# A change to a kernel

A Trainium2 kernel in Tile. Each change is traced through the code before it is run; then its result is given, and at the end why.

## The inputs

The reference program's inputs, by name, type and shape:

~~~text
L0_attn_x: float32 [2, 1024, 512]
L0_attn_ln_gamma: float32 [512]
L0_attn_ln_beta: float32 [512]
L0_attn_W_in: float32 [512, 8]
L0_attn_b_in: float32 [8]
L0_attn_decay_logit: float32 [8]
L0_attn_W_out: float32 [8, 512]
L0_attn_b_out: float32 [512]
L0_attn_D_skip: float32 [512]
L0_attn_W_down: float32 [512, 8]
L0_attn_b_down: float32 [8]
L0_attn_W_up: float32 [8, 512]
L0_attn_b_up: float32 [512]
L0_ffn_W1: float32 [2048, 512]
L0_ffn_W2: float32 [512, 2048]
L0_ffn_W3: float32 [2048, 512]
L1_attn_W_qkv: float32 [1536, 512]
L1_attn_b_qkv: float32 [1536]
L1_attn_W_out: float32 [512, 512]
L1_attn_b_out: float32 [512]
L1_ffn_w_gate: float32 [512, 2048]
L1_ffn_w_up: float32 [512, 2048]
L1_ffn_w_down: float32 [2048, 512]
~~~

## The kernel

This version passes the check below. Parts that the changes do not touch are left out, as marked.

~~~python
import math
from contextlib import ExitStack
import concourse.bass as bass
import concourse.tile as tile
from concourse import mybir
from concourse.masks import make_identity
from concourse._compat import with_exitstack
F32 = mybir.dt.float32
BF16 = mybir.dt.bfloat16
AF = mybir.ActivationFunctionType
ALU = mybir.AluOpType
PSUM = bass.MemoryType.PSUM
P = 128
B, S, D = 2, 1024, 512
N = B * S
TT = 512
NTT = N // TT
NJ = TT // P
KC = D // P
HID = 2048
G = 4
GW = HID // G
NC = HID // P
R = 8
NH, HD = 16, 32
HG = NH * HD // P
QT = S // P
EPS = 1e-5
MASKED = -1e30
@with_exitstack
def two_layers(ctx: ExitStack, tc: tile.TileContext, t: dict, out: bass.AP):
    nc = tc.nc
    cst = ctx.enter_context(tc.tile_pool(name="cst", bufs=1))
# ... lines 34 to 39 stand in the diff
    def ps_wide(name):
        nonlocal wides
        wides += 1
        return ps_pair(name, wides % 3)
    def ps_bank(name, which):
        return ps.tile([P, 512], F32, tag=f"bank{which}", name=name)
    def ps_tr(name):
        return ps_wide(name)[:, 0, :].rearrange("p (k c) -> p k c", c=P)
    x1 = {}
    def load_x(i):
        x1[i] = res.tile([P, NJ, D], F32, tag=f"x1_{i}", name=f"x1_{i}")
# ... lines 51 to 56 stand in the diff
    bqk = cst.tile([P, 2 * HG], F32, name="bqk")
    bo = cst.tile([P, D], F32, name="bo_bc")
    mhalf = cst.tile([P, 4], F32, name="mhalf")
    nc.gpsimd.memset(mhalf, -0.5)
    def rstd(dst, var, name):
        n = var.shape[1]
        ve = sm.tile([P, 4], F32, tag="ve", name=f"ve_{name}")
        nc.vector.tensor_scalar_add(ve[:, :n], var, EPS)
        nc.gpsimd.tensor_tensor(dst, ve[:, :n], mhalf[:, :n], ALU.pow)
    def statistics(mv, rs, src, n, name):
        st = sm.tile([P, 4, 6], F32, tag="st", name=f"st_{name}")
        for j in range(n):
# ... lines 69 to 84 stand in the diff
            nc.tensor.transpose(pt[:, k, :], src[:, k * P : (k + 1) * P], ident)
        d = dst[:, :, j * P : (j + 1) * P]
        if act:
            nc.scalar.copy(d, pt)
        else:
            nc.vector.tensor_copy(d, pt)
    def combine_x(pool, x, y, name):
# ... lines 92 to 102 stand in the diff
        ]
        nc.gpsimd.tensor_add(s[0], w2[:, :, :2, :], w2[:, :, 2:, :])
        nc.gpsimd.tensor_sub(s[1], s[0], w1[:, :, :2, :])
        nc.gpsimd.tensor_sub(s[2], w1[:, :, :2, :], w2[:, :, :2, :])
        nc.gpsimd.tensor_sub(s[3], w1[:, :, 2:, :], s[1])
        return s
    def products(pair, a, x, start=False, stop=False):
        for m in range(2):
            for k in range(2):
                nc.tensor.matmul(
# ... lines 113 to 155 stand in the diff
        wqk[hg] = res.tile([P, KC, 2, P], F32, tag="wqk", name=f"wqk_{hg}", bufs=2)
        for m in range(2):
            nc.sync.dma_start(
                out=wqk[hg][:, :, m, :],
                in_=t["WqkvT"][:, m * D + hg * P : m * D + (hg + 1) * P].rearrange(
# ... lines 161 to 163 left out
    with tc.tile_pool(name="a", bufs=1) as a:
        NU = NC // 2
        w13 = {}
        def load_w13(m):
            pool, tag, bufs = (res, "wqk", 2) if m % 5 in (2, 3) else (a, "w13", 3)
# ... lines 169 to 180 stand in the diff
        for q in range(4):
# ... lines 182 to 200 stand in the diff
            return [ps_bank(f"{name}_{n}", n) for n in range(2)]
        turn = 0
        def one_bank(name):
            nonlocal turn
            turn += 1
            return ps_bank(name, turn % 2)
        had = ident
        step = 1
        while step < P:
            nxt = a.tile([P, P], F32, tag="had", name=f"had{step}", bufs=2)
            v0 = had.rearrange("p (n two h) -> p n two h", two=2, h=step)
            v1 = nxt.rearrange("p (n two h) -> p n two h", two=2, h=step)
            nc.gpsimd.tensor_add(v1[:, :, 0, :], v0[:, :, 0, :], v0[:, :, 1, :])
# ... lines 214 to 244 stand in the diff
        )
# ... lines 246 to 256 stand in the diff
            nc.gpsimd.tensor_copy(b_wide, bcol.unsqueeze(2).to_broadcast([P, KC, P]))
            ones = a.tile([P, P], F32, name="ones_a")
            nc.gpsimd.memset(ones, 1.0)
            pw, pc = two_banks("prep")
            for k in range(KC):
                nc.tensor.transpose(
                    pw[:, k * P : (k + 1) * P], wo_aug[:, k * P : (k + 1) * P], ident
# ... lines 264 to 270 left out
            for k in range(KC):
                nc.tensor.matmul(
                    pc[:, 2 * R : 3 * R], ones, wa[:, k, :], start=(k == 0), stop=(k == KC - 1)
                )
            for k in range(KC):
                nc.tensor.matmul(
                    pc[:, 3 * R : 4 * R], wo_t[:, k, :], wa[:, k, :],
                    start=(k == 0), stop=(k == KC - 1),
                )
# ... lines 280 to 301 stand in the diff
                nc.vector.tensor_mul(s2[i], s2[i], rs0[i])
                rstd(s2[i], s2[i], f"s{i}")
        def to_rank(i, n):
            pu = one_bank(f"pu_{n}_{i}")
            for j in range(NJ):
                nc.tensor.transpose(pu[:, j * P : (j + 1) * P], by_rank[:, j, :], ident)
            sb = row(f"u_{i}") if n == 0 else a.tile(
                [P, TT], F32, tag="rank", name=f"rank_{i}", bufs=2
# ... lines 310 to 314 left out
        def branch_in(i):
            pp = one_bank(f"pp_{i}").rearrange("p (j e) -> p j e", e=P)
            for j in range(NJ):
                for k in range(KC):
                    nc.tensor.matmul(
                        pp[:, j, : 3 * R], xt0[i][:, k, j * P : (j + 1) * P], wp[:, k, :],
                        start=(k == 0), stop=(k == KC - 1),
                    )
            low[i] = sm.tile([P, NJ, 3 * R], F32, tag="low", name=f"low_{i}")
            nc.scalar.copy(low[i], pp[:, :, : 3 * R])
        def branch_scan(i):
            v = by_rank.rearrange("p j (r e) -> p j r e", e=32)
            for j in range(NJ):
                nc.vector.scalar_tensor_tensor(
                    v[:, j, :, :R], spread(low[i][:, j, :R]), s2[i][:, j : j + 1],
                    spread(c_io[:, :R]), ALU.mult, ALU.add,
                )
            u = to_rank(i, 0)
            ht[i] = a.tile([P, TT], F32, tag="ht", name=f"ht_{i}", bufs=2)
            first = (i * TT) % S == 0
            nc.vector.tensor_tensor_scan(
# ... lines 336 to 394 stand in the diff
            up = i in hf_t and (i, half) not in joined
            if up:
                joined.add((i, half))
            banks = two_banks(f"acc_{n}_{i}_{half}")
            for bank, j in zip(banks, js):
# ... lines 400 to 404 left out
            if up:
                for bank, j in zip(banks, js):
                    rows = slice(32 * j, 32 * j + R + 1)
# ... lines 408 to 411 left out
            for bank, j in zip(banks, js):
                r = x1[i][:, j, :]
                nc.vector.tensor_add(r, r, bank)
        joined = set()
        def some_downs(n):
            for _ in range(min(n, len(downs))):
                down(*downs.pop(0))
# ... lines 419 to 469 stand in the diff
                if m < 4 * NU:
                    load_w13(m)
# ... lines 472 to 477 stand in the diff
            (0, m): b.tile([P, S], F32, tag=f"qk{m}", name=f"qk{m}_0", bufs=3) for m in range(2)
        }
        vals = {(0, 0, 0): b.tile([P, D], F32, tag="v", name="v_0_0_0", bufs=12)}
        wv = b.tile([P, KC, D], F32, tag="wvo", name="wv")
        nc.sync.dma_start(
            out=wv, in_=t["WqkvT"][:, 2 * D :].rearrange("(k p) c -> p k c", p=P)
# ... lines 484 to 489 left out
        nc.gpsimd.affine_select(
            out=mask, in_=mask, compare_op=ALU.is_ge, fill=MASKED,
            base=0, pattern=[[-1, P]], channel_multiplier=1,
        )
        identb = b.tile([P, P], BF16, name="identb")
        nc.vector.tensor_copy(identb, ident)
        onesb = b.tile([P, P], BF16, name="onesb")
        nc.gpsimd.memset(onesb, 1.0)
        ones = b.tile([P, HD], F32, name="ones")
        nc.gpsimd.memset(ones, 1.0)
        parts3 = [b.tile([P, QT, 4, HD], BF16, name=f"parts_{i}") for i in range(2)]
# ... lines 501 to 516 stand in the diff
        def piece(name, lhs, rhs, done):
            got = []
            def part(n):
                if n == 0:
                    got.append(ps_bank(name, 1))
# ... lines 522 to 541 left out
        def values(bb, n, j):
            def done(pv):
                if (bb, n, j) not in vals:
                    vals[bb, n, j] = b.tile(
                        [P, D], F32, tag="v", name=f"v_{bb}_{n}_{j}", bufs=12
                    )
                nc.vector.tensor_add(vals[bb, n, j], pv, bv)
            return piece(
                f"pv_{bb}_{n}_{j}", lambda k: xt1[2 * bb + n][:, k, j * P : (j + 1) * P],
                lambda k: wv[:, k, :], done,
            )
        tops, negs = {}, {}
        def maxima(u, qt, c):
            q, k = qk[u, 0], qk[u, 1]
            if qt == 0:
                tops[u] = sm.tile([P, 2, QT, 4], F32, tag="tops", name=f"tops_{u}", bufs=2)
            e = min((qt + 1) * P - c * 512, 512)
            pair = [ps_wide(f"m_{u}_{qt}_{c}_{p}") for p in range(2)]
            for h in range(4):
                rows = slice(h * HD, (h + 1) * HD)
                nc.tensor.matmul(
                    pair[h // 2][:, h % 2, :e], q[rows, qt * P : (qt + 1) * P],
                    k[rows, c * 512 : c * 512 + e], start=True, stop=True,
                )
            for p in range(2):
                if c == qt // 4:
                    d = pair[p][:, :, e - P : e]
                    nc.vector.tensor_add(d, d, mask.unsqueeze(1).to_broadcast([P, 2, P]))
                nc.vector.tensor_reduce(
# ... lines 571 to 601 stand in the diff
            pair = [ps_wide(f"s_{name}_{p}") for p in range(2)]
            for h in range(4):
                rows = slice(h * HD, (h + 1) * HD)
                nc.tensor.matmul(
                    pair[h // 2][:, h % 2, s:], k[rows, kt * P : (kt + 1) * P], q[rows, cols],
                    start=True, stop=False,
                )
# ... lines 609 to 615 stand in the diff
            for p in range(2):
                if kt == 0:
                    pt = b.tile([P, 2, 512], F32, tag=f"acc{p}", name=f"acc_{name}_{p}", bufs=2)
                else:
                    pt = b.tile([P, 2, 512], F32, tag="pt", name=f"pt_{name}_{p}", bufs=5)
# ... lines 621 to 631 left out
        held, sums = {}, {}
        def gather(u, j, kt, s, pts):
            bb, hg = units[u]
# ... lines 635 to 638 left out
            last = kt == 4 * j + 3
            v = vals[bb, kt // NJ, kt % NJ][:, hg * P : (hg + 1) * P]
            for h in range(4):
                rows = slice(h * HD, (h + 1) * HD)
                nc.tensor.matmul(
                    po[rows, s:], v[:, rows], pts[h // 2][:, h % 2, s:],
# ... lines 645 to 658 stand in the diff
                    pw[rows, :], ones, sums[u, j][h // 2][:, h % 2, :],
                    start=True, stop=True, tile_position=(0, h * HD),
                )
            inv[u, j] = b.tile([P, 512], F32, tag="inv", name=f"inv_{u}_{j}", bufs=1)
            nc.scalar.copy(inv[u, j], pw)
        def divide(u, j, q):
# ... lines 665 to 672 left out
        def project_out(m):
# ... lines 674 to 676 left out
            return piece(
                f"po_{m}",
                lambda k: att[m // QT * HG + k, m // NJ % 2][:, m % NJ * P : (m % NJ + 1) * P],
                lambda k: wout[:, k, :], done,
            )
        first = [
            (u, qt, c) for u in range(len(units)) for qt in range(QT) for c in range(qt // 4 + 1)
        ]
# ... lines 685 to 696 stand in the diff
                    rest.append((lo, per * u - ahead - 1, project(u, x // 2, x % 2)))
# ... lines 698 to 711 stand in the diff
        def load_first_gu(m):
            w = first_gu[0, m] = res.tile([P, 2, KC, P], F32, tag="wqk", name=f"gu_0_{m}", bufs=2)
            nc.sync.dma_start(out=w, in_=t["gu"][m])
# ... lines 715 to 729 stand in the diff
                ready = [x for x in rest if x[0] <= n]
                if not ready:
                    return False
                x = min(ready, key=lambda x: x[1])
                rest.remove(x)
# ... lines 735 to 745 stand in the diff
                > last - n
                for last in {x[1] for x in rest}
            )
        for x in range(4):
# ... lines 750 to 775 stand in the diff
                f(*args)
    with tc.tile_pool(name="c", bufs=1, reuse_waits="tile") as c_:
        units = [(pb, g, half) for pb in range(2) for g in range(G) for half in range(2)]
        gu_w = dict(first_gu)
        def load_gu(n, m):
            pb, g, half = units[n]
# ... lines 782 to 794 left out
            hi = c_.tile([P, 2, TT], F32, tag="hi", name=f"hi_{name}")
            lo = c_.tile([P, 2, TT], F32, tag="lo", name=f"lo_{name}")
            first = c_.tile([P, 4, TT], BF16, tag="first", name=f"first_{name}")
# ... lines 798 to 826 left out
        tt = None
# ... lines 828 to 834 left out
        def some_downs(n):
            for _ in range(min(n, len(downs))):
                down(*downs.pop(0))
        for n, (pb, g, half) in enumerate(units):
# ... lines 839 to 845 stand in the diff
                load_down(0)
            if half == 0:
                h = [
                    c_.tile([P, 4, TT], F32, tag="h", name=f"h_{n}_{m}", bufs=4) for m in range(2)
                ]
            def hook(at):
                if at < 3 or half == 0 and at > 4:
# ... lines 853 to 860 stand in the diff
                load_gu(n + 2, 0)
                load_gu(n + 2, 1)
            if half == 0 and n + 2 < len(units):
                load_down(n // 2 + 1)
            if half == 1:
                for m, i in enumerate((i0, i1)):
# ... lines 867 to 883 left out
    def at_groups(rows, fill=0.0):
# ... lines 885 to 890 left out
    row = np.ones((R + 2, D), np.float32)
# ... lines 892 to 901 left out
        "decay": at_groups(v["L0_attn_decay_logit"].reshape(R, 1), -1e4),
# ... lines 903 to 907 left out
        "Wo_by": at_groups(row),
# ... lines 909 to 934 left out
~~~

## The check

Each version is built for the chip and then run in the instruction-level simulator with its race detector on. The run must end, and the outputs must be finite and agree with the reference within bounds. A version can fail by a data race, a semaphore race, a deadlock, NaN or inf, wrong values, a read of memory that it has not written, or a refusal by the build. The simulator fills memory that was never written with NaN and refuses most reads of bytes that still belong to an earlier tile. Tile gives a tile its slot at its first write; tiles of one tag take their slots in the order in which the code first writes them, while other ready work may be reordered; a deadlock over slots is found when the kernel is built.

## Change 1, to the kernel above

~~~diff
--- before.py
+++ after.py
@@ -34,6 +34,22 @@
     res = ctx.enter_context(tc.tile_pool(name="res", bufs=1))
     sm = ctx.enter_context(tc.tile_pool(name="sm", bufs=3))
     ps = ctx.enter_context(tc.tile_pool(name="ps", bufs=1, space=PSUM))
+    def mark():
+        return len(nc.cur_bb.bb.instructions)
+    def in_program_order(start):
+        engines = [e.engine for e in (nc.tensor, nc.vector, nc.scalar, nc.gpsimd)]
+        last = {}
+        for ins in nc.cur_bb.bb.instructions[start:]:
+            if ins.engine in engines:
+                if ins.engine in last:
+                    tc.add_manual_dep(
+                        ins, last[ins.engine],
+                        mybir.DependencyInfo(
+                            mybir.DependencyClass.NoSync, mybir.DependencyReason.DATA
+                        ),
+                        reason="program order",
+                    )
+                last[ins.engine] = ins.name
     wides = 0
     def ps_pair(name, which):
         return ps.tile([P, 2, 512], F32, tag=f"wide{which}", name=name)
@@ -51,6 +67,7 @@
         for j in range(NJ):
             r = i * TT + j * P
             nc.sync.dma_start(out=x1[i][:, j, :], in_=t["x"][r : r + P, :])
+    start0 = mark()
     load_x(0)
     ident = cst.tile([P, P], F32, name="ident")
     make_identity(nc, ident)
@@ -69,16 +86,12 @@
             nc.vector.bn_stats(st[:, j, :], src[:, j, :])
             nc.vector.bn_aggr(mv[:, j, :], st[:, j, :])
         rstd(rs, mv[:, :, 1], name)
-    def scaled(dst, src, mv, rs, j):
-        nc.vector.tensor_scalar(
-            dst, src, mv[:, j, 0:1], rs[:, j : j + 1], ALU.subtract, ALU.mult
+    def offsets(nm, mv, rs):
+        nc.vector.scalar_tensor_tensor(nm, mv[:, :, 0], -1.0, rs, ALU.mult, ALU.mult)
+    def scaled(dst, src, nm, rs, j):
+        nc.scalar.activation(
+            dst, src, AF.Identity, scale=rs[:, j : j + 1], bias=nm[:, j : j + 1]
         )
-    def normalize(dst, src, n, name):
-        mv = sm.tile([P, 4, 2], F32, tag="mv", name=f"mv_{name}")
-        rs = sm.tile([P, 4], F32, tag="rs", name=f"rs_{name}")
-        statistics(mv[:, :n], rs[:, :n], src, n, name)
-        for j in range(n):
-            scaled(dst[:, j, :], src[:, j, :], mv, rs, j)
     def transpose_row(dst, src, j, bank, act):
         pt = bank.rearrange("p (k c) -> p k c", c=P)
         for k in range(KC):
@@ -92,11 +105,14 @@
         tt = [
             pool.tile([P, 2, TT], F32, tag=f"t{n}", name=f"t{n}_{name}") for n in (1, 2, 4)
         ]
-        nc.vector.tensor_sub(tt[0], y[:, :2, :], x[:, :2, :])
-        nc.vector.tensor_sub(tt[1], y[:, 2:, :], tt[0])
-        nc.vector.tensor_sub(y[:, :2, :], y[:, 2:, :], y[:, :2, :])
-        nc.vector.tensor_sub(tt[2], x[:, 2:, :], tt[1])
-        return tt[0], tt[1], y[:, :2, :], tt[2]
+        tt.insert(2, y[:, :2, :])
+        def first():
+            nc.vector.tensor_sub(tt[0], y[:, :2, :], x[:, :2, :])
+            nc.vector.tensor_sub(tt[1], y[:, 2:, :], tt[0])
+        def second():
+            nc.vector.tensor_sub(tt[2], y[:, 2:, :], y[:, :2, :])
+            nc.vector.tensor_sub(tt[3], x[:, 2:, :], tt[1])
+        return tt, first, second
     def combine_w(pool, w1, w2, name):
         s = [
             pool.tile([P, 2, 2, P], F32, tag=f"s{m}", name=f"s{m}_{name}") for m in range(1, 5)
@@ -113,43 +129,47 @@
                     pair[:, m, :], a[:, m, k, :], x[:, k, :],
                     start=start and k == 0, stop=stop and k == 1, skip_group_check=True,
                 )
-    def activate(h, e, pair):
-        nc.vector.tensor_add(e, e, pair)
-        nc.scalar.activation(h, e[:, 0, :], AF.Silu)
-        nc.vector.tensor_mul(h, h, e[:, 1, :])
-    def gate_up(pool, name, w1, w2, x, y, tt, h, hook, first=False):
-        s = combine_w(pool, w1, w2, name)
+    def gate_up(pool, name, w1, w2, s, x, y, tt, h, hook, order="", first=None):
         e = [pool.tile([P, 2, TT], F32, tag=f"e{m}", name=f"e{m}_{name}") for m in range(1, 4)]
         pa, pb, pc = (ps_pair(f"p{m}_{name}", m) for m in range(3))
-        def second():
+        def gate(h, e, pair):
+            nc.vector.tensor_add(e, e, pair)
+            nc.scalar.activation(h, e[:, 0, :], AF.Silu)
+        def up(h, e):
+            nc.vector.tensor_mul(h, h, e[:, 1, :])
+        def other_half():
             products(pb, w1[:, :, 2:, :], x[:, 2:, :], start=True, stop=True)
-            activate(h(0, 0), e[0], pb)
+            gate(h(0, 0), e[0], pb)
             hook(3)
+            up(h(0, 0), e[0])
         products(pa, w1[:, :, :2, :], x[:, :2, :], start=True)
         nc.scalar.copy(e[0], pa)
         hook(0)
-        if first:
-            second()
-            tt = tt()
+        if order == "early":
+            other_half()
+            y, tt = first()
         products(pc, s[0], tt[0], start=True)
         hook(1)
         products(pa, s[1], tt[1])
         nc.scalar.copy(e[1], pa)
         hook(2)
-        if not first:
-            second()
+        if not order:
+            other_half()
         products(pa, s[2], tt[2])
         nc.scalar.copy(e[2], pa)
+        gate(h(1, 1), e[2], pc)
+        if order == "late":
+            other_half()
         hook(4)
-        activate(h(1, 1), e[2], pc)
+        up(h(1, 1), e[2])
         products(pc, s[3], y[:, 2:, :], stop=True)
-        activate(h(0, 1), e[1], pc)
+        gate(h(0, 1), e[1], pc)
         hook(5)
+        up(h(0, 1), e[1])
         products(pa, w2[:, :, 2:, :], tt[3], stop=True)
         nc.scalar.activation(h(1, 0), pa[:, 0, :], AF.Silu)
         nc.vector.tensor_mul(h(1, 0), h(1, 0), pa[:, 1, :])
         hook(6)
-        return tt
     xt0, xt1 = {}, {}
     wqk = {}
     def load_qk(hg):
@@ -169,12 +189,15 @@
             w13[m] = pool.tile([P, 2, KC, P], F32, tag=tag, name=f"w13_{m}", bufs=bufs)
             nc.sync.dma_start(out=w13[m], in_=t["W13"][m % NC])
         w2h = a.tile([P, 4, NC, P], F32, name="w2h")
-        def const(name, shape, bc=False):
+        def const(name, shape, bc=False, queue=nc.sync):
             sb = a.tile(shape, F32, name=f"{name}_sb")
-            nc.sync.dma_start(out=sb, in_=t[name].partition_broadcast(P) if bc else t[name])
+            queue.dma_start(out=sb, in_=t[name].partition_broadcast(P) if bc else t[name])
             return sb
-        gcol, bcol, dcol = (const(n, [P, KC]) for n in ("gcol", "bcol", "dcol"))
-        w_io = const("W_io", [P, KC, 2 * R])
+        gcol, dcol, w_io, dlogit = (
+            const(n, shape, queue=nc.scalar) for n, shape in (
+                ("gcol", [P, KC]), ("dcol", [P, KC]), ("W_io", [P, KC, 2 * R]), ("decay", [P, 1])
+            )
+        )
         load_w13(0)
         load_x(1)
         load_w13(1)
@@ -182,19 +205,19 @@
             nc.sync.dma_start(out=w2h[:, q], in_=t["W2q"][q])
             if q < 3:
                 load_w13(q + 2)
+        bcol = const("bcol", [P, KC])
         b_io = const("b_io", [P, 2 * R], True)
-        dlogit = const("decay", [P, 1])
         gd = const("gamma", [P, D], True)
         wo_aug, wup_aug = const("Wo_aug", [P, D]), const("Wup_aug", [P, D])
         def row(name):
             return a.tile([P, D], F32, tag="row", name=name, bufs=3)
+        factors = {}
         for name in ("dskip", "Wo_by"):
-            tmp = row(f"{name}_tmp")
+            factors[name] = row(f"{name}_tmp")
             nc.sync.dma_start(
-                out=tmp, in_=t[name].partition_broadcast(P) if name == "dskip" else t[name]
-            )
-            m = gd if name == "dskip" else wo_aug
-            nc.gpsimd.tensor_mul(m, m, tmp)
+                out=factors[name],
+                in_=t[name].partition_broadcast(P) if name == "dskip" else t[name],
+            )
         nc.sync.dma_start(out=bqk, in_=t["bqk"])
         nc.sync.dma_start(out=bo, in_=t["bo"].partition_broadcast(P))
         def two_banks(name):
@@ -214,31 +237,30 @@
             nc.gpsimd.tensor_sub(v1[:, :, 1, :], v0[:, :, 0, :], v0[:, :, 1, :])
             had = nxt
             step *= 2
-        def fwht_w2(q):
-            eng, tags = (nc.gpsimd, ("x1_2", "x1_3")) if q == 1 else (nc.vector, ("xt_2", "xt_3"))
-            bufs = [res.tile([P, NC, P], F32, tag=tag, name=f"w2{tag}_{q}") for tag in tags]
+        w2x = {}
+        def fwht_rows(q):
+            tags = ("x1_2", "x1_3") if q % 2 else ("xt_2", "xt_3")
+            w2x[q] = [res.tile([P, NC, P], F32, tag=tag, name=f"w2{tag}_{q}") for tag in tags]
             for c in range(0, NC, 4):
                 bank = one_bank(f"pw_{q}_{c}")
                 nc.tensor.matmul(bank, had, w2h[:, q, c : c + 4, :], start=True, stop=True)
                 nc.scalar.activation(
-                    bufs[0][:, c : c + 4, :].rearrange("p c d -> p (c d)"), bank,
+                    w2x[q][0][:, c : c + 4, :].rearrange("p c d -> p (c d)"), bank,
                     AF.Copy, scale=1.0 / math.sqrt(HID),
                 )
-            src = bufs[0]
-            for n, step in enumerate((1, 2, 4, 8)):
-                dst = w2h[:, q] if n == 3 else bufs[(n + 1) % 2]
-                v0 = src.rearrange("p (n two h) d -> p n two h d", two=2, h=step)
-                v1 = dst.rearrange("p (n two h) d -> p n two h d", two=2, h=step)
-                eng.tensor_add(v1[:, :, 0], v0[:, :, 0], v0[:, :, 1])
-                eng.tensor_sub(v1[:, :, 1], v0[:, :, 0], v0[:, :, 1])
-                src = dst
+        def fwht_step(q, n):
+            src = w2x[q][n % 2]
+            dst = w2h[:, q] if n == 3 else w2x[q][(n + 1) % 2]
+            v0 = src.rearrange("p (n two h) d -> p n two h d", two=2, h=1 << n)
+            v1 = dst.rearrange("p (n two h) d -> p n two h d", two=2, h=1 << n)
+            nc.vector.tensor_add(v1[:, :, 0], v0[:, :, 0], v0[:, :, 1])
+            nc.vector.tensor_sub(v1[:, :, 1], v0[:, :, 0], v0[:, :, 1])
         wp = a.tile([P, KC, 3 * R], F32, name="wp")
         woa = a.tile([P, R], F32, name="woa")
         c_io = a.tile([P, 2 * R], F32, name="c_io")
         cs_a = a.tile([P, R], F32, name="cs_a")
         decay = a.tile([P, 1], F32, name="decay_sig")
         by_rank = a.tile([P, NJ, P], F32, name="by_rank")
-        nc.scalar.activation(decay, dlogit, AF.Sigmoid)
         nc.gpsimd.memset(by_rank, 0.0)
         nc.gpsimd.memset(
             by_rank.rearrange("p j (r e) -> p j r e", e=32)[:, :, :, R : R + 2], 1.0
@@ -246,11 +268,15 @@
         nc.gpsimd.memset(woa, 0.0)
         def per_dim(v):
             return v.unsqueeze(2).to_broadcast([P, KC, R])
-        nc.gpsimd.tensor_mul(wp[:, :, :R], w_io[:, :, :R], per_dim(gcol))
-        nc.gpsimd.tensor_mul(wp[:, :, R : 2 * R], w_io[:, :, R:], per_dim(gcol))
-        nc.gpsimd.tensor_mul(wp[:, :, 2 * R :], wp[:, :, R : 2 * R], per_dim(gcol))
-        nc.gpsimd.tensor_mul(wp[:, :, 2 * R :], wp[:, :, 2 * R :], per_dim(dcol))
+        def prepare_first():
+            nc.scalar.activation(decay, dlogit, AF.Sigmoid)
+            nc.gpsimd.tensor_mul(wp[:, :, :R], w_io[:, :, :R], per_dim(gcol))
+            nc.gpsimd.tensor_mul(wp[:, :, R : 2 * R], w_io[:, :, R:], per_dim(gcol))
+            nc.gpsimd.tensor_mul(wp[:, :, 2 * R :], wp[:, :, R : 2 * R], per_dim(gcol))
+            nc.gpsimd.tensor_mul(wp[:, :, 2 * R :], wp[:, :, 2 * R :], per_dim(dcol))
         def prepare():
+            nc.gpsimd.tensor_mul(gd, gd, factors["dskip"])
+            nc.gpsimd.tensor_mul(wo_aug, wo_aug, factors["Wo_by"])
             wa = wp[:, :, R : 2 * R]
             b_wide, wo_t = row("b_wide"), row("wo_t")
             b_wide, wo_t = (v.rearrange("p (k c) -> p k c", c=P) for v in (b_wide, wo_t))
@@ -280,22 +306,25 @@
             nc.vector.tensor_add(c_io, b_io, pc[:, : 2 * R])
             nc.vector.tensor_copy(cs_a, pc[:, 2 * R : 3 * R])
             nc.vector.tensor_copy(woa[:32, :], pc[:32, 3 * R : 4 * R])
-        mv0 = [sm.tile([P, NJ, 2], F32, name=f"mv0_{i}", bufs=1) for i in range(NTT)]
-        rs0 = [sm.tile([P, NJ], F32, name=f"rs0_{i}", bufs=1) for i in range(NTT)]
-        mvy = [sm.tile([P, NJ, 2], F32, name=f"mvy_{i}", bufs=1) for i in range(NTT)]
-        sty = [sm.tile([P, NJ, 6], F32, name=f"sty_{i}", bufs=1) for i in range(NTT)]
-        s2, low, ht, hf_t = {}, {}, {}, {}
+        def stats_tiles(name, *shape):
+            return [sm.tile([P, NJ, *shape], F32, name=f"{name}_{i}", bufs=1) for i in range(NTT)]
+        mv0, rs0, nm0 = stats_tiles("mv0", 2), stats_tiles("rs0"), stats_tiles("nm0")
+        mvy, sty = stats_tiles("mvy", 2), stats_tiles("sty", 6)
+        s2, low, ht, hf_t, xr, ys = {}, {}, {}, {}, {}, {}
+        def ln_stats(i, half):
+            js = slice(2 * half, 2 * half + 2)
+            statistics(mv0[i][:, js], rs0[i][:, js], x1[i][:, js, :], 2, f"a{i}_{half}")
         def ln_in(i, half, act=None):
             js = slice(2 * half, 2 * half + 2)
             if half == 0:
                 xt0[i] = res.tile([P, KC, TT], F32, tag=f"xt_{i}", name=f"xt0_{i}")
-            statistics(mv0[i][:, js], rs0[i][:, js], x1[i][:, js, :], 2, f"a{i}_{half}")
+            offsets(nm0[i][:, js], mv0[i][:, js], rs0[i][:, js])
             z = a.tile([P, 2, D], F32, tag="z", name=f"z0_{i}_{half}")
             for m in range(2):
                 j = 2 * half + m
-                scaled(z[:, m, :], x1[i][:, j, :], mv0[i], rs0[i], j)
+                scaled(z[:, m, :], x1[i][:, j, :], nm0[i], rs0[i], j)
             for m, bank in enumerate(two_banks(f"pt_a{i}_{half}")):
-                transpose_row(xt0[i], z[:, m, :], 2 * half + m, bank, act or m)
+                transpose_row(xt0[i], z[:, m, :], 2 * half + m, bank, act if act is not None else m)
             if half:
                 s2[i] = sm.tile([P, NJ], F32, tag="s2", name=f"s2_{i}", bufs=2)
                 nc.vector.tensor_mul(s2[i], mv0[i][:, :, 1], rs0[i])
@@ -336,59 +365,75 @@
                 ht[i], decay.to_broadcast([P, TT]), u,
                 0.0 if first else ht[i - 1][:, TT - 1 : TT], ALU.mult, ALU.add,
             )
-        def branch_out(i, half):
-            banks = two_banks(f"pe_{i}_{half}")
-            for bank, j in zip(banks, (2 * half, 2 * half + 1)):
-                rows = slice(32 * j, 32 * j + R + 2)
-                nc.tensor.matmul(
-                    bank, ht[i][rows, j * P : (j + 1) * P], wo_aug[rows, :],
-                    start=True, stop=True,
-                )
-            for bank, j in zip(banks, (2 * half, 2 * half + 1)):
-                x, y = row(f"xn_{i}_{j}"), row(f"y_{i}_{j}")
-                scaled(x, x1[i][:, j, :], mv0[i], rs0[i], j)
-                nc.gpsimd.tensor_mul(y, x, gd)
-                nc.vector.scalar_tensor_tensor(
-                    y, y, s2[i][:, j : j + 1], bank, ALU.mult, ALU.add
-                )
-                nc.gpsimd.tensor_add(y, y, x)
-                nc.vector.bn_stats(sty[i][:, j, :], y)
-                nc.vector.bn_aggr(mvy[i][:, j, :], sty[i][:, j, :])
-                nc.gpsimd.tensor_add(x1[i][:, j, :], x1[i][:, j, :], y)
+        def load_again(i, j):
+            r = i * TT + j * P
+            xr[i, j] = row(f"xr_{i}_{j}")
+            nc.sync.dma_start(out=xr[i, j], in_=t["x"][r : r + P, :])
+        def branch_scale(i, j):
+            x = xr[i, j]
+            scaled(x, x, nm0[i], rs0[i], j)
+            ys[i, j] = row(f"y_{i}_{j}")
+            nc.gpsimd.tensor_mul(ys[i, j], x, gd)
+        def branch_out(i, j):
+            bank = one_bank(f"pe_{i}_{j}")
+            rows = slice(32 * j, 32 * j + R + 2)
+            nc.tensor.matmul(
+                bank, ht[i][rows, j * P : (j + 1) * P], wo_aug[rows, :], start=True, stop=True
+            )
+            y = ys[i, j]
+            nc.vector.scalar_tensor_tensor(y, y, s2[i][:, j : j + 1], bank, ALU.mult, ALU.add)
+            nc.gpsimd.tensor_add(y, y, xr.pop((i, j)))
+        def branch_add(i, j):
+            y = ys.pop((i, j))
+            nc.vector.bn_stats(sty[i][:, j, :], y)
+            nc.vector.bn_aggr(mvy[i][:, j, :], sty[i][:, j, :])
+            nc.gpsimd.tensor_add(x1[i][:, j, :], x1[i][:, j, :], y)
+        s3 = {}
+        def each(v):
+            return v.unsqueeze(2).to_broadcast([P, NJ, R])
+        def alike(v):
+            return v.unsqueeze(1).to_broadcast([P, NJ, R])
         def branch_mlp(i):
             ph = one_bank(f"ph_{i}").rearrange("p (j e) -> p j e", e=P)
             for j in range(NJ):
                 nc.tensor.matmul(
                     ph[:, j, :R], ht[i][:, j * P : (j + 1) * P], woa, start=True, stop=True
                 )
-            s3 = sm.tile([P, NJ], F32, tag="rs", name=f"s3_{i}")
-            rstd(s3, mvy[i][:, :, 1], f"y{i}")
-            def each(v):
-                return v.unsqueeze(2).to_broadcast([P, NJ, R])
-            def alike(v):
-                return v.unsqueeze(1).to_broadcast([P, NJ, R])
+            s3[i] = sm.tile([P, NJ], F32, tag="rs", name=f"s3_{i}")
+            rstd(s3[i], mvy[i][:, :, 1], f"y{i}")
             q, m = low[i][:, :, R : 2 * R], low[i][:, :, 2 * R :]
             nc.vector.tensor_mul(m, m, each(s2[i]))
             nc.vector.tensor_add(q, q, m)
             nc.vector.tensor_add(q, q, ph[:, :, :R])
             nc.vector.tensor_mul(m, each(mvy[i][:, :, 0]), alike(cs_a))
             nc.vector.tensor_sub(q, q, m)
-            nc.vector.tensor_mul(q, q, each(s3))
+        def branch_relu(i):
+            q = low[i][:, :, R : 2 * R]
+            nc.vector.tensor_mul(q, q, each(s3[i]))
             nc.vector.tensor_add(q, q, alike(c_io[:, R:]))
             v = by_rank.rearrange("p j (r e) -> p j r e", e=32)
             for j in range(NJ):
                 nc.vector.tensor_scalar_max(v[:, j, :, :R], spread(q[:, j, :]), 0.0)
         def branch_rank(i):
             hf_t[i] = to_rank(i, 1)
+        mv1 = [sm.tile([P, NJ, 2], F32, name=f"mv1_{i}", bufs=1) for i in range(2)]
+        rs1 = [sm.tile([P, NJ], F32, name=f"rs1_{i}", bufs=1) for i in range(2)]
+        def ln_next_stats(i, half):
+            js = slice(2 * half, 2 * half + 2)
+            statistics(mv1[i][:, js], rs1[i][:, js], x1[i][:, js, :], 2, f"d{i}_{half}")
         def ln_next(i, half):
+            js = slice(2 * half, 2 * half + 2)
             z = a.tile([P, 2, D], F32, tag="z", name=f"z_{i}_{half}")
-            normalize(z, x1[i][:, 2 * half : 2 * half + 2, :], 2, f"d{i}_{half}")
+            nm = sm.tile([P, 2], F32, tag="nm", name=f"nm_{i}_{half}")
+            offsets(nm, mv1[i][:, js], rs1[i][:, js])
+            for m in range(2):
+                scaled(z[:, m, :], x1[i][:, 2 * half + m, :], nm, rs1[i][:, js], m)
             if half == 0:
                 xt1[i] = res.tile([P, KC, TT], F32, tag=f"xt_{i}", name=f"xt1_{i}")
             for m, bank in enumerate(two_banks(f"pt_d{i}_{half}")):
                 transpose_row(xt1[i], z[:, m, :], 2 * half + m, bank, m)
-            if half:
-                nc.gpsimd.tensor_add(x1[i], x1[i], bo.unsqueeze(1).to_broadcast([P, NJ, D]))
+            for j in range(2 * half, 2 * half + 2):
+                nc.gpsimd.tensor_add(x1[i][:, j, :], x1[i][:, j, :], bo)
         h0, downs = {}, []
         def down(n, i, half):
             h, js = h0[n, i], (2 * half, 2 * half + 1)
@@ -419,51 +464,85 @@
         between = {}
         def put0(n, at, *what):
             between.setdefault((n, at), []).append(what)
-        for i in range(2):
-            put0(0, 3, branch_in, i)
-        for q in range(4):
-            put0(q // 2, 4 + 2 * (q % 2), fwht_w2, q)
+        put0(0, 3, branch_in, 0)
+        for q, n in enumerate(((0, 1), (0, 4), (1, 2), (1, 4))):
+            put0(*n, fwht_rows, q)
+            for m in range(4):
+                n, at = (0, (2, 4, 5, 6)[m]) if q == 0 else divmod(4 * q + 3 + m, 7)
+                put0(n, at, fwht_step, q, m)
         put0(1, 0, prepare)
-        put0(1, 3, load_x, 2)
-        put0(1, 3, load_x, 3)
+        put0(1, 5, branch_scan, 0)
+        put0(2, 2, branch_scan, 1)
+        put0(2, 6, load_x, 2)
+        put0(2, 6, load_x, 3)
         for base in (0, NU):
-            i = 2 * base // NU
-            put0(base + 1, 1, branch_scan, i)
-            put0(base + 1, 2, branch_scan, i + 1)
-            for n, at in enumerate((3, 4, 5, 6) if base else (3, 5, 6, 6)):
-                put0(base + 1, at, branch_out, i + n // 2, n % 2)
-            for n in range(2):
-                put0(base + 2, 2 * n, branch_mlp, i + n)
-                put0(base + 2, 2 * n + 2, branch_rank, i + n)
-        for n in range(4):
-            put0(NU - 3 + n // 2, 1 + 4 * (n % 2), ln_in, 2 + n // 2, n % 2)
-            put0(NU + 2 + n // 2, (2, 5)[n % 2], ln_next, n // 2, n % 2)
+            i, d = 2 * base // NU, 1 if base else 3
+            if base:
+                put0(base, 1, branch_scan, i)
+                put0(base, 5, branch_scan, i + 1)
+            for m in range(2 * NJ):
+                n, at = base + d + m // 2, 3 * (m % 2)
+                for f in (load_again, branch_scale, branch_out, branch_add):
+                    put0(n, at, f, i + m // NJ, m % NJ)
+                    at += 1
+            for m in range(2):
+                n = base + d + 2 * m + 2
+                for at, f in enumerate((branch_mlp, branch_relu, branch_rank)):
+                    put0(n, at, f, i + m)
+        for m in range(4):
+            i, half = m // 2, m % 2
+            n = NU - 3 + i
+            put0(n, 3 * half, ln_stats, 2 + i, half)
+            put0(n, 3 * half + 2, ln_in, 2 + i, half)
+            put0(NU + 1 + m, 1, ln_next_stats, i, half)
+            put0(NU + 1 + m, 3, ln_next, i, half)
         put0(NU - 1, 1, branch_in, 2)
-        put0(NU - 1, 5, branch_in, 3)
+        put0(NU - 1, 3, branch_in, 3)
+        for half in range(2):
+            ln_stats(0, half)
         for half in range(2):
             ln_in(0, half, True)
+        prepare_first()
         for half in range(2):
-            ln_in(1, half, True)
-        tt = None
+            ln_stats(1, half)
+        tt, next_tt, second = None, None, None
+        def begin():
+            nonlocal tt
+            for half in range(2):
+                ln_in(1, half, True)
+            tt, make_first, make_second = combine_x(a, xt0[0], xt0[1], "a0")
+            make_first()
+            branch_in(1)
+            make_second()
+            return xt0[1], tt
+        def unit_weights(n):
+            w1, w2 = w13.pop(2 * n), w13.pop(2 * n + 1)
+            return w1, w2, combine_w(a, w1, w2, f"a{n}")
+        weights_of = {0: unit_weights(0)}
         for n in range(2 * NU):
             i0 = 2 * (n // NU)
-            x, y = xt0[i0], xt0[i0 + 1]
-            if n == 0:
-                tt = lambda: combine_x(a, xt0[0], xt0[1], "a0")
-            if n == NU:
-                tt = combine_x(a, x, y, "a1")
             for m in range(2):
                 h0[n, i0 + m] = a.tile(
                     [P, 2, TT], F32, tag="h0", name=f"h0_{n}_{i0 + m}", bufs=6
                 )
+            if n == NU:
+                tt = next_tt
+                second()
             def hook(at):
+                nonlocal second, next_tt
                 for f, *args in between.pop((n, at), ()):
                     f(*args)
                 if n >= 3:
                     some_downs((1, 1, 0, 1, 1, 1, 3)[at] if n < 5 else (0, 0, 0, 1, 1, 0, 2)[at])
-            tt = gate_up(
-                a, f"a{n}", w13.pop(2 * n), w13.pop(2 * n + 1), x, y, tt,
-                lambda m, i: h0[n, i0 + i][:, m, :], hook, n == 0,
+                if at == 5 and n + 1 < 2 * NU:
+                    weights_of[n + 1] = unit_weights(n + 1)
+                if (n, at) == (NU - 1, 5):
+                    next_tt, first, second = combine_x(a, xt0[2], xt0[3], "a1")
+                    first()
+            gate_up(
+                a, f"a{n}", *weights_of.pop(n), xt0[i0], xt0.get(i0 + 1), tt,
+                lambda m, i: h0[n, i0 + i][:, m, :], hook,
+                {0: "early", 2: "late"}.get(n, ""), begin,
             )
             downs += [(n, i0 + i, half) for i in range(2) for half in range(2)]
             for m in (2 * n + 5, 2 * n + 6):
@@ -472,6 +551,7 @@
         load_qk(0)
         load_qk(1)
         some_downs(len(downs))
+    in_program_order(start0)
     first_gu = {}
     with tc.tile_pool(name="b", bufs=1, reuse_waits="tile") as b:
         qk = {
@@ -501,16 +581,32 @@
         for z in parts3:
             nc.gpsimd.memset(z, 0.0)
         last_z = {}
-        def ln_last(i, half):
+        mv_l = [sm.tile([P, NJ, 2], F32, name=f"mv_l_{i}", bufs=1) for i in range(2)]
+        rs_l, nm_l = (
+            [sm.tile([P, NJ], F32, name=f"{n}_l_{i}", bufs=1) for i in range(2)]
+            for n in ("rs", "nm")
+        )
+        def last_stats(i, j):
+            st = sm.tile([P, 4, 6], F32, tag="st", name=f"st_l_{i}_{j}")
+            nc.vector.bn_stats(st[:, 0, :], x1[i][:, j, :])
+            nc.vector.bn_aggr(mv_l[i - 2][:, j, :], st[:, 0, :])
+            if j % 2:
+                js = slice(j - 1, j + 1)
+                rstd(rs_l[i - 2][:, js], mv_l[i - 2][:, js, 1], f"l{i}_{j}")
+        def last_norm(i, half):
+            js = slice(2 * half, 2 * half + 2)
+            nm, rs = nm_l[i - 2][:, js], rs_l[i - 2][:, js]
+            offsets(nm, mv_l[i - 2][:, js], rs)
             z = last_z[i, half] = b.tile([P, 2, D], F32, tag="pt", name=f"z_{i}_{half}", bufs=5)
-            normalize(z, x1[i][:, 2 * half : 2 * half + 2, :], 2, f"d{i}_{half}")
-            if half:
-                nc.gpsimd.tensor_add(x1[i], x1[i], bo.unsqueeze(1).to_broadcast([P, NJ, D]))
-        def ln_row(i, j):
+            for m in range(2):
+                r = x1[i][:, 2 * half + m, :]
+                scaled(z[:, m, :], r, nm, rs, m)
+                nc.gpsimd.tensor_add(r, r, bo)
+        def last_row(i, j):
             if j == 0:
                 xt1[i] = res.tile([P, KC, TT], F32, tag=f"xt_{i}", name=f"xt1_{i}")
             transpose_row(
-                xt1[i], last_z[i, j // 2][:, j % 2, :], j, ps_bank(f"pt_d{i}_{j}", 1), j % 2
+                xt1[i], last_z[i, j // 2][:, j % 2, :], j, ps_wide(f"pt_d{i}_{j}")[:, 0, :], j % 2
             )
         att = {}
         units = [(bb, hg) for bb in range(B) for hg in range(HG)]
@@ -571,31 +667,31 @@
                     out=tops[u][:, c, qt, 2 * p : 2 * p + 2], in_=pair[p][:, :, :e],
                     axis=mybir.AxisListType.X, op=ALU.max,
                 )
-        def shifts(u):
-            top = tops.pop(u)
-            nc.vector.tensor_tensor(
-                top[:, 0, QT // 2 :], top[:, 0, QT // 2 :], top[:, 1, QT // 2 :], ALU.max
-            )
+        left = {}
+        def larger(u):
+            top = tops[u][:, :, NJ:]
+            nc.vector.tensor_tensor(top[:, 0], top[:, 0], top[:, 1], ALU.max)
+        def shift_part(u, half, m):
+            qs = slice(half * NJ, (half + 1) * NJ)
+            if m == 0:
+                left[u, half] = sm.tile([P, 2, NJ, 4], F32, tag="left", name=f"left_{u}_{half}")
+            top = left[u, half][:, m - 1] if m else tops[u][:, 0, qs]
+            z = parts3[u % 2][:, qs, :, m]
+            nc.scalar.mul(z, top, -1.0)
+            if m < 2:
+                nc.gpsimd.tensor_add(left[u, half][:, m], top, z)
+        def shift_rows(u, half):
             z = parts3[u % 2]
-            rest = sm.tile([P, 2, QT, 4], F32, tag="rest", name=f"rest_{u}", bufs=2)
-            nc.vector.tensor_scalar_mul(z[:, :, :, 0], top[:, 0], -1.0)
-            nc.vector.scalar_tensor_tensor(
-                rest[:, 0], top[:, 0], -1.0, z[:, :, :, 0], ALU.mult, ALU.subtract
-            )
-            nc.vector.tensor_copy(z[:, :, :, 1], rest[:, 0])
-            nc.vector.tensor_sub(rest[:, 1], rest[:, 0], z[:, :, :, 1])
-            nc.vector.tensor_copy(z[:, :, :, 2], rest[:, 1])
-        def shift_rows(u):
-            z = parts3[u % 2]
-            px = ps_bank(f"px_{u}", 1).bitcast(BF16).rearrange("p (t c) -> p t c", c=P)
-            for qt in range(QT):
+            px = ps_wide(f"px_{u}_{half}")[:, 0, :].bitcast(BF16)
+            px = px.rearrange("p (t c) -> p t c", c=P)
+            for qt in range(NJ):
                 nc.tensor.transpose(
-                    px[:, qt, :], z[:, qt].rearrange("p h e -> p (h e)"), identb
-                )
-            negs[u] = b.tile([P, S], BF16, tag="neg", name=f"neg_{u}", bufs=2)
-            nc.vector.tensor_copy(negs[u], px.rearrange("p t c -> p (t c)"))
+                    px[:, qt, :], z[:, half * NJ + qt].rearrange("p h e -> p (h e)"), identb
+                )
+            negs[u, half] = b.tile([P, TT], BF16, tag="neg", name=f"neg_{u}_{half}", bufs=4)
+            nc.vector.tensor_copy(negs[u, half], px[:, :NJ].rearrange("p t c -> p (t c)"))
         def weights(u, j, kt):
-            q, k, neg = qk[u, 0], qk[u, 1], negs[u]
+            q, k, neg = qk[u, 0], qk[u, 1], negs[u, j]
             name = f"{u}_{j}_{kt}"
             s = max(0, kt - 4 * j) * P
             cols = slice(j * 512 + s, (j + 1) * 512)
@@ -609,7 +705,7 @@
             for h in range(4):
                 rows = slice(h * HD, h * HD + 3)
                 nc.tensor.matmul(
-                    pair[h // 2][:, h % 2, s:], onesb[rows, :], neg[rows, cols],
+                    pair[h // 2][:, h % 2, s:], onesb[rows, :], neg[rows, s:],
                     start=False, stop=True,
                 )
             got = []
@@ -645,14 +741,15 @@
                     start=(kt == 0), stop=last, tile_position=(0, h * HD),
                 )
             if kt:
+                eng = nc.vector if per * u + 4 * j + kt + ahead >= len(second) else nc.gpsimd
                 for acc, pt in zip(sums[u, j], pts):
-                    nc.gpsimd.tensor_add(acc[:, :, s:], acc[:, :, s:], pt[:, :, s:])
+                    eng.tensor_add(acc[:, :, s:], acc[:, :, s:], pt[:, :, s:])
             if last:
                 att[u, j] = b.tile([P, 512], F32, tag="att", name=f"att_{u}_{j}", bufs=12)
                 nc.scalar.copy(att[u, j], po)
         inv = {}
         def total(u, j):
-            pw = ps_bank(f"w_{u}_{j}", 1)
+            pw = ps_wide(f"w_{u}_{j}")[:, 0, :]
             for h in range(4):
                 rows = slice(h * HD, (h + 1) * HD)
                 nc.tensor.matmul(
@@ -685,12 +782,20 @@
         second = [
             (u, j, kt) for u in range(len(units)) for j in range(2) for kt in range(4 * j + 4)
         ]
-        per, ahead = len(second) // len(units), 14
-        rest, fixed = [], {}
+        per, ahead = len(second) // len(units), 13
+        rest, fixed, middle = [], {}, {}
         def put(n, *what):
             fixed.setdefault(n, []).append(what)
+        def put_mid(n, *what):
+            middle.setdefault(n, []).append(what)
         for u in range(len(units)):
-            rest.append((per * u - 2, per * u - 1, [(shift_rows, u)]))
+            for half in range(2):
+                n = per * u - ahead + (3, 11)[half]
+                if half:
+                    put_mid(n + 1, larger, u)
+                for m in range(3):
+                    put_mid(n + 2 + m, shift_part, u, half, m)
+                put(n + 4, shift_rows, u, half)
             if u:
                 lo = per * (u - 2) if u > 1 else -ahead
                 for x in range(4):
@@ -698,14 +803,14 @@
             if u > 1:
                 put(per * (u - 2) - 1, load_qk, units[u][1])
             for j in range(2):
-                n = per * u + 8 * j + 3
-                rest.append((n + 3, n + 4, [(total, u, j)]))
+                put(min(per * u + 8 * j + 7, per * len(units) + 2), total, u, j)
         for x in range(4):
-            rest.append((-ahead, x - 2, values(0, 0, x)))
-            rest.append((-ahead, x - 1, values(0, 1, x)))
-            put(3 * x - 1, ln_last, 2 + x // 2, x % 2)
+            rest.append((-ahead, x, values(0, 0, x)))
+            rest.append((-ahead, 7 + x, values(0, 1, x)))
             for j in range(2):
-                rest.append((3 * x + 1, 3 * x + 3, [(ln_row, 2 + x // 2, 2 * (x % 2) + j)]))
+                put(2 * x + j - 12, last_stats, 2 + x // 2, 2 * (x % 2) + j)
+                put(2 * x - 9, last_row, 2 + x // 2, 2 * (x % 2) + j)
+            put(2 * x - 10, last_norm, 2 + x // 2, x % 2)
             rest.append((per, per * 4 + x, values(1, 0, x)))
             rest.append((per * 3 + 5 + x, per * 4 + 2 + x, values(1, 1, x)))
         put(per * 4 + 5, load_out)
@@ -715,15 +820,11 @@
         for m in range(2):
             put(per * 6, load_first_gu, m)
         for m in range(QT):
-            lo, hi = (per * 4 + 7, per * 6 + 2)
-            if m >= NJ:
-                lo, hi = per * 6 + 4 * (m - NJ + 1), per * 8 - 1
+            lo, hi = (per * 5 + 6, per * 6 + 3) if m < NJ else (per * 6, per * 8 - 6)
             rest.append((lo, hi, project_out(m)))
         def do_first(n):
             u, qt, c = first[n]
             maxima(u, qt, c)
-            if n + 1 == len(first) or first[n + 1][0] != u:
-                shifts(u)
         open_parts = []
         def one_part(n):
             if not open_parts:
@@ -735,11 +836,13 @@
                 open_parts.extend(x[2])
             f, *args = open_parts.pop(0)
             f(*args)
-            if f == total:
-                u, j = args
-                for q in range(4):
-                    put(n + 1 + q // 2, divide, u, j, q)
             return True
+        def what_is_fixed(n):
+            for f, *args in fixed.pop(n, ()):
+                f(*args)
+                if f == total:
+                    for q in range(4):
+                        put(n + 1 + (q * 2 // 3 if n < len(second) else 0), divide, *args, q)
         def late(n):
             return any(
                 sum(len(x[2]) for x in rest if x[0] <= n and x[1] <= last) + len(open_parts)
@@ -750,26 +853,31 @@
             for f, *args in project(0, x // 2, x % 2):
                 f(*args)
         behind = None
+        start = mark()
         for n in range(-ahead, len(second)):
             now = weights(*second[n]) if n >= 0 else None
+            for f, *args in middle.pop(n, ()):
+                f(*args)
             if behind is not None:
                 gather(*behind)
             behind = now
+            if n < 0:
+                one_part(n)
             if n + ahead < len(first):
                 do_first(n + ahead)
-            one_part(n)
+            if n >= 0 or n % 2:
+                one_part(n)
             while late(n) and one_part(n):
                 pass
-            for f, *args in fixed.pop(n, ()):
-                f(*args)
+            what_is_fixed(n)
+        in_program_order(start)
         gather(*behind)
         n = len(second)
         for m in range(QT, QT + NJ):
             rest.append((n, n + 9, project_out(m)))
         while rest or open_parts or fixed:
             one_part(n)
-            for f, *args in fixed.pop(n, ()):
-                f(*args)
+            what_is_fixed(n)
             n += 1
         for m in range(QT + NJ, N // P):
             for f, *args in project_out(m):
@@ -839,7 +947,9 @@
             i0, i1 = 2 * pb, 2 * pb + 1
             x, y = xt1[i0], xt1[i1]
             if g == half == 0:
-                tt = combine_x(c_, x, y, f"c{pb}")
+                tt, *make = combine_x(c_, x, y, f"c{pb}")
+                for f in make:
+                    f()
             if n == 0:
                 for m in range(2, 6):
                     load_gu(m // 2, m % 2)
@@ -853,8 +963,9 @@
                     some_steps(4)
                 if at in (4, 6):
                     some_downs(1 if at == 4 else 3)
+            w1, w2 = gu_w.pop((n, 0)), gu_w.pop((n, 1))
             gate_up(
-                c_, f"c{n}", gu_w.pop((n, 0)), gu_w.pop((n, 1)), x, y, tt,
+                c_, f"c{n}", w1, w2, combine_w(c_, w1, w2, f"c{n}"), x, y, tt,
                 lambda m, i: h[i][:, 2 * half + m, :], hook,
             )
             if 1 <= n and n + 2 < len(units):
~~~

### Trace

1. The hunks, in order.
- `mark` and `in_program_order` add NoSync edges on tensor, vector, scalar and gpsimd. `start0` is marked before `load_x(0)`.
- `offsets`/`scaled` move the normalisation to ScalarE. `combine_x` is split into two halves and gains a `t4` tile.
- `gate_up` takes `s`, `order` and `first`.
- Constant loads are spread over two queues. `factors` holds two "row" tiles.
- `fwht_rows`/`fwht_step` split the W2 transform over tags xt_2, xt_3, x1_2, x1_3.
- `prepare_first`, `ln_stats`, `ln_in`, `load_again`, `branch_scale`, `branch_out`, `branch_add`, `branch_mlp` and `branch_relu` are split. The `put0` table is rewritten and `in_program_order(start0)` closes the phase.
- The attention phase gets `last_*`, `shift_part`, `left`, half-size `negs`, px and pw on wide banks, `ahead` 13, a `middle` table and a second `in_program_order`.
- The last phase calls the new `combine_x` and `gate_up`.

2. What do the edges impose? For each instruction on one of the four engines, `tc.add_manual_dep(ins, last[ins.engine], ...)` ties it to the preceding instruction of that engine, and `last[ins.engine] = ins.name` moves on. From `start0` to the end of the first phase, each compute engine's order is therefore exactly the code order. The scheduler can no longer hoist a late read above an earlier stalled write. Where all slots of a rotating tag are taken, one of the old tiles must thus have its last access before the new tile's first write in code order, wherever all of these are on one engine.

3. The "row" tag, 3 slots. `dskip` and `Wo_by` take two and `b_wide` the third. `wo_t` needs one back, and `prepare` first runs `nc.gpsimd.tensor_mul(gd, gd, factors["dskip"])`, which frees it. In the branch, m=0 has load (3,0), scale (3,1), out (3,2), add (3,3); m=1 loads at (3,3), put after the add of m=0. At most xr and y are live there. The `u_i` rows belong to the scans at (1,5) and (2,2), before any of these. This tag closes.

4. W2 buffers. Steps of q=0 run at (0,2), (0,4), (0,5), (0,6); q=2 rows come at (1,2), its steps at divmod(11+m, 7) = (1,4), (1,5), (1,6), (2,0). q=1 steps run (1,0) to (1,3), and q=3 rows come at (1,4), steps (2,1) to (2,4). `load_x(2)` and `load_x(3)` are at (2,6), after the last x1_2/x1_3 read. No overlap in code order.

5. `by_rank` is shared. Scans are at (1,5), (2,2), (8,1), (8,5); `branch_relu` at (5,1), (7,1), (11,1), (13,1), each with its `branch_rank` one position later. Nothing rewrites it between a fill and its transpose.

6. "ht", 2 slots. ht_0 is last read by `branch_mlp(0)` at (5,0), ht_1 by `branch_mlp(1)` at (7,0). ht_2 is written at (8,1), ht_3 at (8,5). "low", 3 slots: low_3 is written at (7,3), low_0 last used at (5,1). Both tags have their releases in time.

7. "s2", 2 slots. The tile is made in `ln_in` when `half` is 1: `s2[i] = sm.tile([P, NJ], F32, tag="s2", name=f"s2_{i}", bufs=2)`, followed at once by `nc.vector.tensor_mul(s2[i], mv0[i][:, :, 1], rs0[i])`. NC = 2048/128 = 16 and NU = 8. s2_0 is written before the loop, s2_1 in `begin()` during unit 0. For tiles 2 and 3 the table gives n = NU - 3 + i and at = 3*half + 2, so s2_2 is written at (5,5) and s2_3 at (6,5).

8. Who still reads the old ones? `branch_mlp` is put at n = base + d + 2*m + 2 with base 0, d 3: `branch_mlp(0)` at (5,0), `branch_mlp(1)` at (7,0). It contains `nc.vector.tensor_mul(m, m, each(s2[i]))`. s2_0: `branch_out(0, 3)` is at (4,5) and the mlp read at (5,0), both ahead of (5,5), so s2_2 gets its slot. s2_1: `branch_out(1, 3)` is m=7, n=6, at=3+2=5, and the mlp read at (7,0).

9. Could s2_3 find another slot at (6,5)? s2_2 was written at (5,5) and is read by `branch_out(2, j)` from (9,3) on and by `branch_mlp(2)` at (11,0), so it is live. s2_1 is live until (7,0). Both slots are held when s2_3's first write comes.

10. Could the read at (7,0) go first? The write of s2_3 is a VectorE instruction in `ln_in(3, 1)`, called by hook 5 of unit 6. The read of s2_1 is a VectorE instruction called by hook 0 of unit 7. Both lie between `start0` and `in_program_order(start0)`. The chain makes the read depend on the write, through every VectorE instruction in between; the write needs s2_1's release, and the release depends on the read. That is a cycle, independent of timing. In the old table `branch_mlp(1)` stood at (2,2), far ahead of `ln_in(3, 1)`, so its two slots sufficed.

11. Statistics tiles. `mv0`, `rs0`, `nm0`, `mvy`, `sty` are one slot per name, without rotation. `mlp(0)` at (5,0) follows `branch_add(0, 3)` at (4,6), so mvy is complete when read.

12. Attention, briefly. `negs[u, half]` spans 512 columns; `neg[rows, s:]` matches `cols` from j*512+s to (j+1)*512. `left` has 3 slots and is consumed within three positions. px uses 4 transposes of 128 bf16 in a 512-fp32 bank, and only `px[:, :NJ]` is copied out. The gpsimd `tensor_add` in `shift_part` reads SBUF tiles only, and `larger` works on SBUF too. These do not alter the finding.

13. Forecast. The slot cycle on "s2" is certain on every schedule, since the added edges fix VectorE's order and both slots are held. It would be met while slots are assigned during the build, before any data could be wrong. Expected: a deadlock between s2_3's first write at (6,5) and `branch_mlp(1)`'s read of s2_1 at (7,0).

Verdict before the run: it deadlocks (chance of passing: 4 in 100).

### Result

The version deadlocked.

~~~text
DeadlockException: Deadlock detected!
Tile w13_19_1530 (needed by I-1531, InstDMACopy from kernel.py::190) is waiting for a slot of tag 'w13' of pool 'a' (bufs=3); all of that tag's slots are held by w13_14_987, w13_15_1189, w13_16_1191.
Tile s2_3_1322 (needed by I-1323, InstTensorTensor from kernel.py::330) is waiting for a slot of tag 's2' of pool 'sm' (bufs=2); all of that tag's slots are held by s2_1_338, s2_2_1149.
Tile w13_22_1654 (needed by I-1655, InstDMACopy from kernel.py::190) is waiting for a slot of tag 'wqk' of pool 'res' (bufs=2); all of that tag's slots are held by w13_17_1362, w13_18_1364.
Tile acc_5_1_1_0_1354 (needed by I-1356, InstMatmult from kernel.py::446) is waiting for a slot of tag 'bank0' of pool 'ps' (bufs=1); all of that tag's slots are held by acc_5_1_0_0_1346.
If the tiles on a line above must be live at the same time, raise bufs= for their tag or give some of them another tag.
  line 1042, in kernel: with tile.TileContext(nc) as tc:
~~~

## Trying a fix

Step 10 of the trace found it. The message's `s2` line agrees: `s2_3_1322`, at its `InstTensorTensor`, waits while `s2_1_338` and `s2_2_1149` hold both slots. The repair must supply a third slot, since `branch_mlp(1)` legitimately reads `s2_1` later.

~~~diff
--- before.py
+++ after.py
@@ -327,5 +327,5 @@
                 transpose_row(xt0[i], z[:, m, :], 2 * half + m, bank, act if act is not None else m)
             if half:
-                s2[i] = sm.tile([P, NJ], F32, tag="s2", name=f"s2_{i}", bufs=2)
+                s2[i] = sm.tile([P, NJ], F32, tag="s2", name=f"s2_{i}", bufs=3)
                 nc.vector.tensor_mul(s2[i], mv0[i][:, :, 1], rs0[i])
                 nc.vector.tensor_mul(s2[i], s2[i], rs0[i])
~~~

With three slots, `s2_3` at (6,5) takes the one `s2_0` gave up after (5,0), while `s2_1` and `s2_2` stay live. The cost is one small slot of four fp32 values per partition before padding. The tags `low`, `ht`, `row`, `h0`, `tops`, `att` and `v` were recounted and close. The remaining risk is a fault in the attention phase or in left-out lines that the deadlock hid. Chance of passing: 85 in 100.

The patched version passed the check.

The run confirms that a third "s2" slot removes the deadlock and that no other fault fails the check; the patched version was not run on a chip. The patch cures the fault for the check. It adds no order and keeps every part of the change, at the price of one more small slot. Moving `put0` of `ln_in(3, 1)` to between (7,0) and `branch_in(3)` at (7,3) is another place to mend, untested, so a third slot is not the only repair, as the try has it with "must".

## Why change 1 failed

The deciding rule is in the added code: where edges fix an engine's order, a first write must not need a slot whose last reader stands behind it on that engine. `in_program_order(start0)` supplies those edges. Before the change the first phase had none, and `branch_mlp(1)` also stood ahead of the write in the code. The other lines of the message are likely followers: they wait for work behind the stuck write.

On a chip. The build stops while the instructions are being ordered, so no program exists and nothing reaches a chip.

The trace in hindsight. The forecast was right. Steps 7, 8 and 10 decided it, with step 2 supplying the chained order.

Step 9 is false in one number: it says s2_2 is read "by `branch_out(2, j)` from (9,3) on". With base 8 and d 1, `branch_out(2, 0)` stands at (9,2), and `branch_scan(2)` already reads s2_2 at (8,1). Both come after (6,5), so the slot is still held and the finding stands.

Step 1 is false where it says that `combine_x` gains a `t4` tile: the unchanged lines already create `t1`, `t2` and `t4`, and the change only inserts `y[:, :2, :]` into the list and splits the work. This has no bearing on the deadlock.

Step 3 is false where it gives the `u_i` rows to the scans at (1,5) and (2,2) alone: `branch_scan(2)` and `branch_scan(3)` make `u_2` and `u_3` at (8,1) and (8,5). They stand between the branch steps of the first two tiles and those of the last two, so the "row" tag still closes.

The patched version keeps everything else, so the points on "row", the W2 buffers, `by_rank`, "ht", "low" and the attention tiles produced no failure in the check.

To carry over. When a change pins each engine to code order and moves reads later, list for every rotating tag the positions of first writes and last reads. If a write needing a slot precedes, on the same chained engine, the last read of every tile that holds one of the tag's `bufs` slots, the build deadlocks. The same holds where those last uses are on other engines but depend on the write through any chain.
